# A change to a kernel

A Trainium2 kernel in raw Bass. Each change is traced through the code before it is run; then its result is given, and at the end why.

## The inputs

From the reference program:

~~~python
kernel_name = 'mk_prb_d1_jaxref_r8_2dfa84'
_drawn_inputs = setup_inputs
def setup_inputs(seed: int=0):
    np.random.seed(seed)
    _w = jnp.asarray
    def _L0_attn_setup():
        import jax, jax.numpy as jnp
        import numpy as np
        D_INNER, DT_RANK, D_STATE = (256, 64, 16)
        B_SZ, L = (2, 128)
        key = jax.random.key(seed)
        ks = jax.random.split(key, 4)
        x = jax.random.normal(ks[0], (B_SZ, L, D_INNER), dtype=jnp.float32)
        W_xproj = jax.random.normal(ks[1], (DT_RANK + 2 * D_STATE, D_INNER), dtype=jnp.float32) * (1.0 / np.sqrt(D_INNER))
        W_dt = jax.random.normal(ks[2], (D_INNER, DT_RANK), dtype=jnp.float32) * (1.0 / np.sqrt(DT_RANK))
        b_dt = jax.random.normal(ks[3], (D_INNER,), dtype=jnp.float32) * 0.01
        A_log = jnp.log(jnp.broadcast_to(jnp.arange(1, D_STATE + 1, dtype=jnp.float32), (D_INNER, D_STATE)))
        D = jnp.ones((D_INNER,), dtype=jnp.float32)
        return {'x': x, 'W_xproj': W_xproj, 'W_dt': W_dt, 'b_dt': b_dt, 'A_log': A_log, 'D': D}
    _L0_attn_in = _L0_attn_setup()
    def _L0_ffn_setup():
        import jax, jax.numpy as jnp
        import numpy as np
        B, S, H = (2, 128, 256)
        E, K = (8, 2)
        F = 176
        FS = 704
        NORM_TOPK = False
        def _swiglu(x, wg, wu, wd):
            return jax.nn.silu(x @ wg) * (x @ wu) @ wd
        key = jax.random.key(seed)
        ks = jax.random.split(key, 9)
        s = 0.02
        return {'hidden_states': jax.random.normal(ks[0], (B, S, H), dtype=jnp.float32), 'Wr': jax.random.normal(ks[1], (H, E), dtype=jnp.float32) * s, 'Wg': jax.random.normal(ks[2], (E, H, F), dtype=jnp.float32) * s, 'Wu': jax.random.normal(ks[3], (E, H, F), dtype=jnp.float32) * s, 'Wd': jax.random.normal(ks[4], (E, F, H), dtype=jnp.float32) * s, 'Sg': jax.random.normal(ks[5], (H, FS), dtype=jnp.float32) * s, 'Su': jax.random.normal(ks[6], (H, FS), dtype=jnp.float32) * s, 'Sd': jax.random.normal(ks[7], (FS, H), dtype=jnp.float32) * s, 'Wsg': jax.random.normal(ks[8], (H, 1), dtype=jnp.float32) * s}
    _L0_ffn_in = _L0_ffn_setup()
    _d = {'L0_attn_x': _L0_attn_in['x'], 'L0_attn_W_xproj': _L0_attn_in['W_xproj'], 'L0_attn_W_dt': _L0_attn_in['W_dt'], 'L0_attn_b_dt': _L0_attn_in['b_dt'], 'L0_attn_A_log': _L0_attn_in['A_log'], 'L0_attn_D': _L0_attn_in['D'], 'L0_ffn_Wr': _L0_ffn_in['Wr'], 'L0_ffn_Wg': _L0_ffn_in['Wg'], 'L0_ffn_Wu': _L0_ffn_in['Wu'], 'L0_ffn_Wd': _L0_ffn_in['Wd'], 'L0_ffn_Sg': _L0_ffn_in['Sg'], 'L0_ffn_Su': _L0_ffn_in['Su'], 'L0_ffn_Sd': _L0_ffn_in['Sd'], 'L0_ffn_Wsg': _L0_ffn_in['Wsg']}
    _x0 = _d['L0_attn_x']
    _d['L0_attn_x'] = jax.random.normal(jax.random.fold_in(jax.random.key(seed), 1), (2, 512, 256), dtype=_x0.dtype)
    del _x0
    return _d
def setup_inputs(seed=0):
    import zlib
    import numpy as np
    out = dict(_drawn_inputs(seed))
    spreads = {'L0_attn_D': (1.0, 0.6)}
    factors = {'L0_attn_b_dt': 36.513,
     'L0_ffn_Wr': 8.0,
     'L0_ffn_Wg': 8.0,
     'L0_ffn_Wu': 8.0,
     'L0_ffn_Wd': 8.0,
     'L0_ffn_Sg': 8.0,
     'L0_ffn_Su': 8.0,
     'L0_ffn_Sd': 8.0,
     'L0_ffn_Wsg': 8.0}
    for name, (base, spread) in spreads.items():
        noise = np.random.default_rng([zlib.crc32(name.encode()), seed]).standard_normal(out[name].shape)
        drawn = base * np.exp(spread * noise) if base else spread * noise
        out[name] = jnp.asarray(drawn.astype(out[name].dtype))
    for name, factor in factors.items():
        out[name] = (out[name] * factor).astype(out[name].dtype)
    return out
~~~

## The kernel

This version passes the check below. Parts that the changes do not touch are left out, as marked.

~~~python
from contextlib import ExitStack
import concourse.bass as bass
from concourse import mybir
ALU = mybir.AluOpType
ACT = mybir.ActivationFunctionType
AX = mybir.AxisListType
F32 = mybir.dt.float32
F32R = mybir.dt.float32r
BF16 = mybir.dt.bfloat16
P = 128
NB = 2
L = 512
H = 256
KC = H // P
TB = L // P
NT = NB * TB
R = 64
N = 16
E = 8
FE = 176
FS = 704
F = FS + E * FE
# ... lines 23 to 34 stand in the diff
            return ctx.enter_context(nc.sbuf_tensor(name, shape, dt))
        def sem(name):
            return ctx.enter_context(nc.semaphore(name))
        def sems(name, n):
            return [sem(f"{name}{k}") for k in range(n)]
        ps = ctx.enter_context(nc.psum_tensor("ps", [P, 8, 512], F32))
        xt = sb("xt", [P, NT, H])
        xn = sb("xn", [P, NT, H])
        yacc = sb("yacc", [P, NT, H])
        xnT = sb("xnT", [P, KC, NB * L])
        xh = sb("xh", [P, KC, NB * L], F32R)
        xl = sb("xl", [P, KC, NB * L], F32R)
        delta = sb("delta", [P, KC, NB * L])
        u = sb("u", [P, KC, NB * L])
        soft = sb("soft", [P, KC, NB * L])
# ... lines 50 to 56 stand in the diff
        A = sb("A", [P, KC * N])
        dd = sb("dd", [P, KC, P])
        warm = sb("warm", [P, L], BF16)
        con = sb("con", [P, P + E * E])
        ident = con[:, 0:P]
        lower = con[:, P:P + E * E].rearrange("p (a b) -> p a b", a=E)
        sel = sb("sel", [SK, N * P + F], BF16)
        stats = sb("stats", [P, NT, 6])
        mv = sb("mv", [P, NT, 2])
        ve = sb("ve", [P, NT])
        sd = sb("sd", [P, NT])
# ... lines 68 to 74 stand in the diff
        rsum = sb("rsum", [P, NT, 2])
        pr = sb("pr", [P, NT, E])
        beats = sb("beats", [P, TB, E, E])
# ... lines 78 to 89 stand in the diff
        th = sb("th", [P, 2, L])
        us = sb("us", [P, 2, L])
        cb = sb("cb", [P, 2, L])
        ag = sb("ag", [P, 2, L])
        hid = sb("hid", [P, 2, L])
        wg_r = sb("wg_r", [P, 2, 2, KC, P])
        wg_h = sb("wg_h", [P, 2, 2, KC, P], F32R)
# ... lines 97 to 110 stand in the diff
        xn_dve = sem("xn_dve")
        xn_act = sem("xn_act")
        xnT_ps = sem("xnT_ps")
        xnT_ready = sems("xnT_ready", KC)
        xh_ready = sem("xh_ready")
        xl_ready = sem("xl_ready")
        sm_ps = sem("sm_ps")
# ... lines 118 to 131 stand in the diff
        A_exp = sem("A_exp")
        A_ready = sem("A_ready")
        lg_ready = sem("lg_ready")
# ... lines 135 to 144 stand in the diff
        c_ps = sem("c_ps")
        c_copied = sem("c_copied")
        dA_ready = sem("dA_ready")
        scanned = sem("scanned")
        hT_ready = sem("hT_ready")
        y_added = sem("y_added")
        wh_ready = sem("wh_ready")
        wl_first = sems("wl_first", 2)
# ... lines 153 to 155 left out
        tanh_ready = sem("tanh_ready")
        us_ready = sem("us_ready")
        ag_ready = sem("ag_ready")
        q_ready = sem("q_ready")
        hid_ready = sem("hid_ready")
# ... lines 161 to 167 stand in the diff
            return slice(TB * b, TB * b + TB)
        def tokens(b):
            return slice(L * b, L * b + L)
        def state(b, n0, i):
            return N * b + n0 + 2 * i
# ... lines 173 to 194 left out
        def _(sp):
            xv = x.rearrange("(t p) d -> p t d", p=P)
            ov = out.rearrange("(t p) d -> p t d", p=P)
            sp.dma_start(xt[:, tiles(0), :], xv[:, tiles(0), :]).then_inc(x_in[0], 16)
# ... lines 199 to 205 stand in the diff
                if b == 0 and n0 in (2, 3):
                    sp.wait_ge(wl_first[slot], 1)
                elif not (b == 0 and n0 < 2):
                    sp.wait_ge(wl_ready, m - 3)
                if n0 == N:
                    sp.dma_start(wg_r[:, slot, :, :, 0:TAIL], wgu_tail).then_inc(wg_in[slot], 16)
                else:
                    src = wgu[bass.ds(n0 + 2 * i, 1)].rearrange("a p g k f -> (a p) g k f")
                    sp.dma_start(wg_r[:, slot, :, :, :], src).then_inc(wg_in[slot], 16)
            def load_down(b, n0, i):
                m, slot = chunk(b, n0, i), chunk_slot(b, n0)
                if not (b == 0 and n0 < 2):
                    sp.wait_ge(down_done, m - 1)
                if n0 == N:
                    sp.dma_start(wd_r[0:TAIL, slot, :], wd[N * P:F, :]).then_inc(wd_in[slot], 16)
                else:
                    sp.dma_start(wd_r[:, slot, :], wd[bass.ds((n0 + 2 * i) * P, P), :]).then_inc(wd_in[slot], 16)
            def store(b):
                for k in range(2):
                    t = slice(TB * b + 2 * k, TB * b + 2 * k + 2)
                    sp.wait_ge(y_final, 2 * b + k + 1)
                    sp.dma_start(ov[:, t, :], yacc[:, t, :]).then_inc(stored, 16)
            load_gate_up(0, 0, 0)
            sp.dma_start(xt[:, tiles(1), :], xv[:, tiles(1), :]).then_inc(x_in[1], 16)
            for b in range(NB):
# ... lines 231 to 237 left out
                with sp.Fori(0, N // 2 - 2) as i:
# ... lines 239 to 242 left out
                load_down(b, N - 1, 0)
            load_down(NB - 1, N, 0)
            for b in range(NB):
                store(b)
# ... lines 247 to 257 stand in the diff
                pool.tensor_tensor(xl[:, :, c], xnT[:, :, c], xh[:, :, c].bitcast(F32), ALU.subtract)\
                    .then_inc(xl_ready, 1)
            def low_w(n0):
# ... lines 261 to 270 stand in the diff
                pool.wait_ge(b_copied, s + 1)
# ... lines 272 to 278 stand in the diff
            def weigh(b, n0, i):
                m, slot, r = chunk(b, n0, i), chunk_slot(b, n0), rows_of(n0)
                pool.wait_ge(us_ready, m + 1)
                pool.wait_ge(c_copied, m + 1)
                pool.tensor_tensor(us[0:r, slot, :], us[0:r, slot, :], cb[0:r, slot, :], ALU.mult)\
                    .then_inc(q_ready, 1)
            def hidden(b, n0, i):
                m, slot, r = chunk(b, n0, i), chunk_slot(b, n0), rows_of(n0)
                pool.wait_ge(q_ready, m + 1)
                pool.wait_ge(ag_ready, m + 1)
                if not (b == 0 and n0 < 2):
                    pool.wait_ge(down_done, m - 1)
                pool.tensor_tensor(hid[0:r, slot, :], ag[0:r, slot, :], us[0:r, slot, :], ALU.mult)\
# ... lines 292 to 336 stand in the diff
                act.wait_ge(xnT_ps, b + 1)
                act.activation(xnT[:, 1, tokens(b)], ps[:, TURNED[b] + 1, :], ACT.Copy).then_inc(xnT_ready[1], 1)
            def low_rank(b):
                act.wait_ge(dtr_ps, b + 1)
                act.activation(dtr[:, b, :], ps[0:R, LOW[b], :], ACT.Copy).then_inc(dtr_ready, 1)
            def high_x(b):
# ... lines 343 to 354 stand in the diff
                act.wait_ge(wg_in[slot], 16 * chunk_use(b, n0, i))
                if not (b == 0 and n0 < 2):
# ... lines 357 to 364 stand in the diff
                c = soft[:, :, tokens(b)]
# ... lines 366 to 374 stand in the diff
            def b_copy(b, n0, i):
                s = state(b, n0, i)
                act.wait_ge(b_ps, s + 1)
                if not (b == 0 and n0 < 2):
                    act.wait_ge(bx_ready, s - 1)
                act.activation(bb[:, n0 % 2, :], ps[:, UB, :], ACT.Copy).then_inc(b_copied, 1)
# ... lines 381 to 387 stand in the diff
                    act.wait_ge(scanned, KC * (s - 1) + kc + 1)
                n = n0 + 2 * i
                act.activation(ps[:, DA + kc, :], delta[:, kc, tokens(b)], ACT.Exp,
                               scale=A[:, bass.ds(kc * N + n, 1)]).then_inc(dA_ready, 1)
            def c_copy(b, n0, i):
# ... lines 393 to 396 left out
                act.activation(cb[0:r, slot, :], ps[0:r, UB, :], ACT.Copy).then_inc(c_copied, 1)
            def halve_up(b, n0, i):
# ... lines 399 to 402 left out
                act.activation(us[0:r, slot, :], ps[0:r, UB, :], ACT.Copy, scale=0.5).then_inc(us_ready, 1)
            def tanh(b, n0, i):
                m, slot, r = chunk(b, n0, i), chunk_slot(b, n0), rows_of(n0)
                act.wait_ge(g_ready, m + 1)
                if not (b == 0 and n0 < 2):
                    act.wait_ge(ag_ready, m - 1)
                act.activation(th[0:r, slot, :], ps[0:r, GB, :], ACT.Tanh, scale=0.5).then_inc(tanh_ready, 1)
            def step(b, n0, i):
# ... lines 411 to 424 left out
                tanh(b, n0, i)
                if scans:
                    b_copy(nb, nn, i)
                    decay(nb, nn, i, 1)
# ... lines 429 to 468 stand in the diff
        def _(dve):
            chain = [0]
            def link(ins):
                chain[0] += 1
                ins.then_inc(dve_chain, 1)
                dve.wait_ge(dve_chain, chain[0])
            def moments(b):
                t = tiles(b)
                dve.wait_ge(x_in[b], 16)
                for k in range(TB * b, TB * b + TB):
                    last = dve.bn_stats(stats[:, k, :], xt[:, k, :])
                link(last)
                for k in range(TB * b, TB * b + TB):
                    last = dve.bn_aggr(mv[:, k, :], stats[:, k, :])
                link(last)
                dve.tensor_scalar(ve[:, t], mv[:, t, 1], EPS, None, ALU.add).then_inc(ve_ready, 1)
            def roots(b):
                t = tiles(b)
                dve.wait_ge(sd_ready, b + 1)
                link(dve.reciprocal(rs[:, t], sd[:, t]))
                link(dve.tensor_tensor(rt[:, t], rs[:, t], rs[:, t], ALU.mult))
                link(dve.tensor_tensor(rt[:, t], rt[:, t], ve[:, t], ALU.mult))
                link(dve.tensor_scalar(rt[:, t], rt[:, t], -0.5, 1.5, ALU.mult, ALU.add))
# ... lines 492 to 528 stand in the diff
                                  ALU.subtract)
                dve.tensor_scalar(lg[:, t, E], sm[:, t, SM_G], -1.0, 80.0, ALU.mult, ALU.min).then_inc(lg_ready, 1)
            def route(b):
                t = tiles(b)
                dve.wait_ge(eg_ready, b + 1)
# ... lines 534 to 540 stand in the diff
                own = pr[:, t, :, None].to_broadcast([P, TB, E, E])
                dve.tensor_tensor(beats[:, :, :, :], other, own, ALU.is_gt)
                link(dve.tensor_tensor(ties[:, :, :, :], other, own, ALU.is_equal))
                link(dve.tensor_tensor(ties[:, :, :, :], ties[:, :, :, :],
# ... lines 545 to 554 stand in the diff
                dve.wait_ge(wh_ready, m + 1)
                dve.tensor_tensor(wg_l[:, slot, :, :, w], wg_r[:, slot, :, :, w],
                                  wg_h[:, slot, :, :, w].bitcast(F32), ALU.subtract).then_inc(wl_ready, 1)
            def scan(b, n0, i):
# ... lines 559 to 562 left out
                for kc in range(KC):
                    dve.wait_ge(dA_ready, KC * s + kc + 1)
                    dve.tensor_tensor_scan(h[:, slot, kc, :], ps[:, DA + kc, :], bx[:, slot, kc, :], 0.0,
                                           ALU.mult, ALU.add).then_inc(scanned, 1)
            def add_y(b, n0, i):
# ... lines 568 to 573 left out
                for j in range(TB):
                    t = TB * b + j
                    last = dve.scalar_tensor_tensor(yacc[:, t, :], hT[:, j, :], sm[:, t, bass.ds(SM_C + n, 1)],
                                                    before[:, t, :], ALU.mult, ALU.add)
                last.then_inc(y_added, 1)
            def silu(b, n0, i):
                m, slot, r = chunk(b, n0, i), chunk_slot(b, n0), rows_of(n0)
                dve.wait_ge(tanh_ready, m + 1)
                if not (b == 0 and n0 < 2):
                    dve.wait_ge(hid_ready, m - 1)
                dve.scalar_tensor_tensor(ag[0:r, slot, :], th[0:r, slot, :], 1.0, ps[0:r, GB, :],
                                         ALU.add, ALU.mult).then_inc(ag_ready, 1)
            def finish(b):
                dve.wait_ge(y_added, N * (b + 1))
                dve.wait_ge(down_done, (N + 1) * (b + 1))
                for k in range(2):
                    t = slice(TB * b + 2 * k, TB * b + 2 * k + 2)
                    dve.tensor_tensor(yacc[:, t, :], yacc[:, t, :], acc[:, 2 * k:2 * k + 2, :], ALU.add)\
                       .then_inc(y_final, 1)
            def step(b, n0, i):
# ... lines 594 to 599 left out
                    add_y(b, n0 - 1, i)
                if nb < NB:
                    low_w(nb, nn, i)
                silu(b, n0, i)
# ... lines 604 to 648 stand in the diff
        @block.tensor
# ... lines 650 to 659 stand in the diff
                last.then_inc(xnT_ps, 1)
            def low_rank(b):
                for kc in range(KC):
                    pe.wait_ge(xnT_ready[kc], b + 1)
# ... lines 664 to 705 stand in the diff
                pe.wait_ge(scanned, KC * (s + 1))
                if b == 0 and n0 == 0:
                    pe.wait_ge(z_pos, KC * NB)
                else:
                    pe.wait_ge(y_added, s)
                for j in range(TB):
                    for kc in range(KC):
                        last = pe.transpose(hT[:, j, kc * P:(kc + 1) * P], h[:, slot, kc, j * P:(j + 1) * P], ident)
                last.then_inc(hT_ready, 1)
            def project(b, n0, which):
                slot = chunk_slot(b, n0)
                bank, done = ((GB, g_ready), (UB, u_ready))[which]
                c = tokens(b)
                for kc in range(KC):
                    for k, (w, xs) in enumerate(((wg_h, xh), (wg_h, xl), (wg_l, xh))):
                        last = pe.matmul(ps[:, bank, :], w[:, slot, which, kc, :], xs[:, kc, c],
                                         start=kc == 0 and k == 0, stop=kc == KC - 1 and k == 2)
                last.then_inc(done, 1)
            def skip(b):
                if b:
# ... lines 726 to 734 stand in the diff
                                  dd[:, kc, :], start=kc == 0 and j % 2 == 0, stop=True, skip_group_check=True)
            def down(b, n0, i):
                m, slot, r = chunk(b, n0, i), chunk_slot(b, n0), rows_of(n0)
                pe.wait_ge(hid_ready, m + 1)
                pe.wait_ge(wd_in[slot], 16 * chunk_use(b, n0, i))
                for j in range(TB):
                    last = pe.matmul(acc[:, j, :], hid[0:r, slot, j * P:(j + 1) * P], wd_r[0:r, slot, :],
                                     start=False, stop=True, skip_group_check=True)
                last.then_inc(down_done, 1)
            def up_gate(b, n0, i):
                m, slot = chunk(b, n0, i), chunk_slot(b, n0)
                if n0 == 0:
                    pe.wait_ge(xl_ready, b + 1)
                if b == 0 and n0 < 2:
                    pe.wait_ge(wl_first[slot], 1)
# ... lines 750 to 756 stand in the diff
                m = chunk(b, n0, i)
                nb, nn = after(b, n0)
                scans = nn < N and nb < NB
                if not (b == 0 and n0 == 0):
# ... lines 761 to 765 left out
                    if n0 > 0:
                        if b and n0 == 1:
                            skip(b)
# ... lines 769 to 773 left out
                            pe.wait_ge(b_copied, state(nb, nn, i) + 1)
                        spread_c(nb, nn, i)
                if n0 < N:
                    turn_h(b, n0, i)
# ... lines 778 to 785 stand in the diff
            pe.wait_ge(warm_ready, 1)
            wake(WARM)
            pe.wait_ge(con_in, 16)
            turn_x(0)
            wake(3)
# ... lines 791 to 820 stand in the diff
def kernel(L0_attn_x, L0_attn_W_xproj, L0_attn_W_dt, L0_attn_b_dt, L0_attn_A_log, L0_attn_D, L0_ffn_Wr,
           L0_ffn_Wg, L0_ffn_Wu, L0_ffn_Wd, L0_ffn_Sg, L0_ffn_Su, L0_ffn_Sd, L0_ffn_Wsg):
    import ml_dtypes
    import numpy as np
    import concourse.bacc as bacc
    from concourse.bass_utils import run_bass_kernel_spmd
    def f(a):
        return np.asarray(a)
    wx = f(L0_attn_W_xproj)
    gate = np.concatenate([f(L0_ffn_Sg), f(L0_ffn_Wg).transpose(1, 0, 2).reshape(H, E * FE)], axis=1)
    up = np.concatenate([f(L0_ffn_Su), f(L0_ffn_Wu).transpose(1, 0, 2).reshape(H, E * FE)], axis=1)
    gu = np.stack([gate, up]).reshape(2, KC, P, F).transpose(2, 0, 1, 3)
    consts = np.concatenate([np.eye(P, dtype=np.float32),
# ... lines 834 to 849 stand in the diff
        "dskip": f(L0_attn_D).reshape(KC, P).T,
        "consts": consts,
        "selectors": selectors,
    }
    arrays = {k: np.ascontiguousarray(v) for k, v in arrays.items()}
# ... lines 855 to 857 left out
    args["out"] = nc.dram_tensor("out", (NB * L, H), F32, kind="ExternalOutput").ap()
    build(nc, **args)
    r = run_bass_kernel_spmd(nc, [arrays], core_ids=[0])
    return r.results[0]["out"].reshape(NB, L, H)
~~~

## The check

Each version is built for the chip and then run in the instruction-level simulator with its race detector on. The run must end, and the outputs must be finite and agree with the reference within bounds. A version can fail by a data race, a semaphore race, a deadlock, NaN or inf, wrong values, a read of memory that it has not written, or a refusal by the build. The simulator fills memory that was never written with NaN and refuses most reads of bytes that still belong to an earlier tile. The race detector takes semaphore waits and drains, with what follows from them, as order. Queue order serves between TensorE's matmuls and transposes, except in the row-tile case below; on another engine it does not order a compute instruction's write after an earlier compute instruction's read, whatever the distance. It also counts as data races, when nothing orders them, two engines on one PSUM bank and 32-partition quadrant, reads included; two matmuls from different row tiles of one tiling mode into one bank and quadrant; and two Pool instructions in which different Q7 cores both read or both write the same 16 partitions, the cores being counted from each operand's start partition. A wait on an engine's compute instruction covers its earlier compute instructions. Most reads of SBUF or PSUM bytes last written under another tensor's name are refused, padding included.

## Change 1, to the kernel above

~~~diff
--- before.py
+++ after.py
@@ -23,12 +23,13 @@
 TAIL = F - N * P
 TOPK = 2
 EPS = 1e-5
-SM_R, SM_G, SM_C, SM, SMP = 0, E, E + 1, E + 1 + N, 32
+SM_R, SM_G, SM_C, SM_B, SM, SMP = 0, E, E + 1, E + 1 + N, E + 1 + 2 * N, 64
 PARTS, STP = 3, 32
+ROW_B, ROWS = 1 + E, 1 + E + N
 SK = PARTS * STP
 WARM = 16
 DA, HT, GB, UB, ACC = 0, 2, 4, 5, 6
-def build(nc, x, wgu, wgu_tail, wd, wsm, wdel, wb, wdt, bdt, alog, dskip, consts, selectors, out):
+def build(nc, x, wgu, wgu_tail, wd, wsm, wdel, wdt, bdt, alog, dskip, consts, selectors, out):
     ctx = ExitStack()
     with ctx:
         def sb(name, shape, dt=F32):
@@ -50,7 +51,6 @@
         dtr = sb("dtr", [R, NB, L])
         wsm_s = sb("wsm_s", [P, KC, SM])
         wdel_s = sb("wdel_s", [P, KC, R])
-        wb_s = sb("wb_s", [P, KC, SK])
         wdt_s = sb("wdt_s", [R, KC, P])
         bdt_s = sb("bdt_s", [P, KC])
         dsk_s = sb("dsk_s", [P, KC])
@@ -68,7 +68,7 @@
         rs = sb("rs", [P, NT])
         rt = sb("rt", [P, NT])
         nm = sb("nm", [P, NT])
-        sm = sb("sm", [P, NT, SM])
+        sm = sb("sm", [P, NT, SM_B])
         rmx = sb("rmx", [P, NT])
         lg = sb("lg", [P, NT, E + 1])
         eg = sb("eg", [P, NT, E + 1])
@@ -78,12 +78,8 @@
         ties = sb("ties", [P, TB, E, E])
         rank = sb("rank", [P, TB, E])
         zt = sb("zt", [P, NT, PARTS, STP])
-        raw = sb("raw", [SK, NB, 2, L])
-        stack = sb("stack", [SK, NB, 2, L], BF16)
-        mid = sb("mid", [SK, L], BF16)
-        rest = sb("rest", [SK, L])
-        mid_b = sb("mid_b", [SK, L], BF16)
-        rest_b = sb("rest_b", [SK, L])
+        zh = sb("zh", [P, TB, ROWS], BF16)
+        stack = sb("stack", [SK, 1 + NB, L], BF16)
         bb = sb("bb", [P, 2, L])
         bx = sb("bx", [P, 2, KC, L])
         h = sb("h", [P, 2, KC, L])
@@ -97,14 +93,13 @@
         wg_l = sb("wg_l", [P, 2, 2, KC, P], F32R)
         wd_r = sb("wd_r", [P, 2, H])
         x_in = sems("x_in", NB)
-        con_in, wsm_in, wdel_in, wb_in, wdt_in = map(sem, ("con_in", "wsm_in", "wdel_in", "wb_in", "wdt_in"))
+        con_in, wsm_in, wdel_in, wdt_in = map(sem, ("con_in", "wsm_in", "wdel_in", "wdt_in"))
         bdt_in, alog_in, dsk_in, sel_in = map(sem, ("bdt_in", "alog_in", "dsk_in", "sel_in"))
         wg_in = sems("wg_in", 2)
         wd_in = sems("wd_in", 2)
         stored = sem("stored")
         dve_chain = sem("dve_chain")
         act_chain = sem("act_chain")
-        pool_chain = sem("pool_chain")
         ve_ready = sem("ve_ready")
         sd_ready = sem("sd_ready")
         nm_ready = sem("nm_ready")
@@ -118,14 +113,13 @@
         dtr_ps = sem("dtr_ps")
         dtr_first = sem("dtr_first")
         dtr_ready = sem("dtr_ready")
-        rb_ps = sem("rb_ps")
-        rb_ready = sem("rb_ready")
         z_ps = sem("z_ps")
         z_abs = sem("z_abs")
         z_pos = sem("z_pos")
         soft_ready = sem("soft_ready")
         delta_ready = sem("delta_ready")
-        u_written = sems("u_written", NB)
+        u_pool = sem("u_pool")
+        u_dve = sem("u_dve")
         dd_ready = sem("dd_ready")
         warm_ready = sem("warm_ready")
         zt_zero = sem("zt_zero")
@@ -135,10 +129,8 @@
         eg_ready = sem("eg_ready")
         zt_ready = sem("zt_ready")
         zt_ps = sem("zt_ps")
-        rc_ready = sem("rc_ready")
         sm_copied = sem("sm_copied")
-        stack_b = sem("stack_b")
-        stack_c = sem("stack_c")
+        stack_ready = sem("stack_ready")
         b_ps = sem("b_ps")
         b_copied = sem("b_copied")
         bx_ready = sem("bx_ready")
@@ -161,7 +153,9 @@
         down_done = sem("down_done")
         y_final = sem("y_final")
         TURNED, FULL = (0, HT), (0, HT)
-        LOW, SMALL, RAWB = (GB, HT), (UB, ACC + 1), (ACC, ACC)
+        LOW, SMALL = (GB, HT), (UB, HT + 1)
+        TURNED_PARTS = (ACC + 1, GB, GB)
+        STACK_B, STACK_C = (0, 2), (1, 2)
         hT = ps[:, HT:HT + 2, :].rearrange("p a (j d) -> p (a j) d", d=H)
         acc = ps[:, ACC:ACC + 2, :].rearrange("p a (j d) -> p (a j) d", d=H)
         def tiles(b):
@@ -199,7 +193,6 @@
             sp.dma_start(con[:, :], consts).then_inc(con_in, 16)
             sp.dma_start(wdel_s[:, :, :], wdel).then_inc(wdel_in, 16)
             sp.dma_start(wsm_s[:, :, :], wsm).then_inc(wsm_in, 16)
-            sp.dma_start(wb_s[:, :, :], wb).then_inc(wb_in, 16)
             sp.dma_start(wdt_s[:, :, :], wdt).then_inc(wdt_in, 16)
             def load_gate_up(b, n0, i):
                 m, slot = chunk(b, n0, i), chunk_slot(b, n0)
@@ -247,11 +240,6 @@
             sp.wait_ge(stored, 16 * 2 * NB)
         @block.gpsimd
         def _(pool):
-            chain = [0]
-            def link(ins):
-                chain[0] += 1
-                ins.then_inc(pool_chain, 1)
-                pool.wait_ge(pool_chain, chain[0])
             def low_x(b):
                 c = tokens(b)
                 pool.wait_ge(xh_ready, b + 1)
@@ -261,10 +249,10 @@
                 pool.wait_ge(wh_ready, n0 + 1)
                 pool.tensor_tensor(wg_l[:, n0, :, :, :], wg_r[:, n0, :, :, :],
                                    wg_h[:, n0, :, :, :].bitcast(F32), ALU.subtract).then_inc(wl_first[n0], 1)
-            def drift(b):
+            def drift(b, kcs):
                 c = tokens(b)
-                pool.wait_ge(delta_ready, b + 1)
-                pool.tensor_tensor(u[:, :, c], delta[:, :, c], xnT[:, :, c], ALU.mult).then_inc(u_written[b], 1)
+                pool.wait_ge(delta_ready, KC * b + kcs.stop)
+                pool.tensor_tensor(u[:, kcs, c], delta[:, kcs, c], xnT[:, kcs, c], ALU.mult).then_inc(u_pool, 1)
             def drive(b, n0, i):
                 s = state(b, n0, i)
                 slot = n0 % 2
@@ -272,7 +260,8 @@
                 if not (b == 0 and n0 < 2):
                     pool.wait_ge(scanned, KC * (s - 1))
                 if n0 == 0:
-                    pool.wait_ge(u_written[b], 1)
+                    pool.wait_ge(u_pool, b + 1)
+                    pool.wait_ge(u_dve, 1)
                 bs = bb[:, slot, :]
                 pool.tensor_tensor(bx[:, slot, :, :], u[:, :, tokens(b)],
                                    bs[:, None, :].to_broadcast([P, KC, L]), ALU.mult).then_inc(bx_ready, 1)
@@ -292,45 +281,40 @@
                     .then_inc(hid_ready, 1)
             def step(b, n0, i):
                 nb, nn = after(b, n0)
-                weigh(b, n0, i)
+                weighs_first = not (b == 0 and n0 == 0)
+                if weighs_first:
+                    weigh(b, n0, i)
                 if nn < N and nb < NB:
                     drive(nb, nn, i)
+                if not weighs_first:
+                    weigh(b, n0, i)
                 hidden(b, n0, i)
             def between(b, n0):
                 if b + 1 < NB and n0 == 1:
                     low_x(b + 1)
                 if b + 1 < NB and n0 == N - 2:
-                    drift(b + 1)
-            def cut_b():
-                r, s = raw[:, 0, 0, :], stack[:, 0, 0, :]
-                link(pool.tensor_copy(s, r))
-                link(pool.tensor_tensor(rest_b[:, :], r, s, ALU.subtract))
-                link(pool.tensor_copy(mid_b[:, :], rest_b[:, :]))
-                link(pool.tensor_copy(s[STP:2 * STP, :], mid_b[STP:2 * STP, :]))
-                pool.tensor_tensor(s[2 * STP:SK, :], rest_b[2 * STP:SK, :], mid_b[2 * STP:SK, :], ALU.subtract)\
-                    .then_inc(stack_b, 1)
-                pool.wait_ge(stack_b, 1)
+                    drift(b + 1, slice(0, KC))
             pool.memset(warm[:, :], 0.0).then_inc(warm_ready, 1)
             pool.memset(zt[:, :, :, :], 0.0).then_inc(zt_zero, 1)
             low_w(0)
             low_x(0)
-            pool.wait_ge(rb_ready, 1)
-            cut_b()
             low_w(1)
+            drift(0, slice(0, 1))
             drive(0, 0, 0)
             for b in range(NB):
                 steps(pool, b, step, between)
         @block.scalar
         def _(act):
+            act.dma_start(sel[:, :], selectors).then_inc(sel_in, 16)
             act.dma_start(A[:, :], alog).then_inc(alog_in, 16)
             act.dma_start(bdt_s[:, :], bdt).then_inc(bdt_in, 16)
             act.dma_start(dsk_s[:, :], dskip).then_inc(dsk_in, 16)
             def root(b):
                 act.wait_ge(ve_ready, b + 1)
                 act.activation(sd[:, tiles(b)], ve[:, tiles(b)], ACT.Sqrt).then_inc(sd_ready, 1)
-            def normalise(b):
-                act.wait_ge(nm_ready, b + 1)
-                for t in range(TB * b + 2, TB * b + 4):
+            def normalise():
+                act.wait_ge(nm_ready, 1)
+                for t in range(2, 4):
                     act.activation(xn[:, t, :], xt[:, t, :], ACT.Identity, bias=nm[:, t:t + 1], scale=rs[:, t:t + 1])\
                        .then_inc(xn_act, 1)
             def turned_x(b):
@@ -343,12 +327,9 @@
                 for kc in range(KC):
                     act.wait_ge(xnT_ready[kc], b + 1)
                 act.activation(xh[:, :, tokens(b)], xnT[:, :, tokens(b)], ACT.Copy).then_inc(xh_ready, 1)
-            def raw_b(b):
-                act.wait_ge(rb_ps, b + 1)
-                act.activation(raw[:, b, 0, :], ps[0:SK, RAWB[b], :], ACT.Copy).then_inc(rb_ready, 1)
-            def raw_c(b, bank):
-                act.wait_ge(zt_ps, b + 1)
-                act.activation(raw[:, b, 1, :], ps[0:SK, bank, :], ACT.Copy).then_inc(rc_ready, 1)
+            def make_stack(k):
+                act.wait_ge(zt_ps, k + 1)
+                act.activation(stack[:, k, :], ps[0:SK, TURNED_PARTS[k], :], ACT.Copy).then_inc(stack_ready, 1)
             def high_w(b, n0, i):
                 m, slot = chunk(b, n0, i), chunk_slot(b, n0)
                 w = slice(0, rows_of(n0))
@@ -357,8 +338,8 @@
                     act.wait_ge(g_ready, m - 1)
                 act.activation(wg_h[:, slot, :, :, w], wg_r[:, slot, :, :, w], ACT.Copy).then_inc(wh_ready, 1)
             def soft_abs(b):
-                act.wait_ge(z_ps, b + 1)
                 for kc in range(KC):
+                    act.wait_ge(z_ps, KC * b + kc + 1)
                     act.activation(soft[:, kc, tokens(b)], ps[:, FULL[b] + kc, :], ACT.Abs,
                                    bias=bdt_s[:, kc:kc + 1]).then_inc(z_abs, 1)
             def soft_exp(b):
@@ -366,9 +347,10 @@
                 act.wait_ge(z_abs, KC * (b + 1))
                 act.activation(c, c, ACT.Exp, scale=-1.0).then_inc(act_chain, 1)
             def soft_log(b):
-                c = soft[:, :, tokens(b)]
                 act.wait_ge(act_chain, b + 1)
-                act.activation(c, c, ACT.Ln, bias=1.0).then_inc(soft_ready, 1)
+                for kc in range(KC):
+                    c = soft[:, kc, tokens(b)]
+                    act.activation(c, c, ACT.Ln, bias=1.0).then_inc(soft_ready, 1)
             def router_exp(b):
                 act.wait_ge(lg_ready, b + 1)
                 act.activation(eg[:, tiles(b), :], lg[:, tiles(b), :], ACT.Exp).then_inc(eg_ready, 1)
@@ -381,7 +363,7 @@
             def decay(b, n0, i, kc):
                 s = state(b, n0, i)
                 if n0 == 0:
-                    act.wait_ge(delta_ready, b + 1)
+                    act.wait_ge(delta_ready, KC * b + kc + 1)
                 if b == 0 and n0 == 0:
                     act.wait_ge(A_ready, 1)
                 else:
@@ -429,40 +411,38 @@
                 if nb < NB:
                     c_copy(nb, nn, i)
             def between(b, n0):
+                if b + 1 < NB and n0 == 0:
+                    soft_abs(b + 1)
+                    soft_exp(b + 1)
                 if b + 1 < NB and n0 == 1:
                     router_exp(b + 1)
                 if b + 1 < NB and n0 == N - 2:
                     soft_log(b + 1)
-                    raw_c(b + 1, GB)
+                    make_stack(2)
             root(0)
             high_w(0, 0, 0)
-            normalise(0)
-            root(1)
+            normalise()
             turned_x(0)
             high_x(0)
             high_w(0, 1, 0)
-            act.dma_start(sel[:, :], selectors).then_inc(sel_in, 16)
-            raw_b(0)
+            root(1)
             act.wait_ge(alog_in, 16)
             act.activation(A[:, :], A[:, :], ACT.Exp).then_inc(A_exp, 1)
-            router_exp(0)
             act.wait_ge(bdt_in, 16)
             soft_abs(0)
             soft_exp(0)
+            router_exp(0)
             soft_log(0)
-            normalise(1)
+            make_stack(0)
             halve_up(0, 0, 0)
+            turned_x(1)
             tanh(0, 0, 0)
-            turned_x(1)
             b_copy(0, 0, 0)
             for kc in range(KC):
                 decay(0, 0, 0, kc)
-            raw_c(0, ACC)
+            high_x(1)
             low_rank(1)
-            raw_b(1)
-            high_x(1)
-            soft_abs(1)
-            soft_exp(1)
+            make_stack(1)
             for b in range(NB):
                 steps(act, b, step, between)
         @block.vector
@@ -492,37 +472,37 @@
                 link(dve.tensor_tensor(rs[:, t], rs[:, t], rt[:, t], ALU.mult))
                 dve.scalar_tensor_tensor(nm[:, t], mv[:, t, 0], -1.0, rs[:, t], ALU.mult, ALU.mult)\
                    .then_inc(nm_ready, 1)
-            def normalise(b):
-                for k in range(TB * b, TB * b + 2):
+            def normalise(b, count):
+                for k in range(TB * b, TB * b + count):
                     dve.tensor_scalar(xn[:, k, :], xt[:, k, :], mv[:, k, 0:1], rs[:, k:k + 1],
                                       ALU.subtract, ALU.mult).then_inc(xn_dve, 1)
             def turned_x(b):
                 dve.wait_ge(xnT_ps, b + 1)
                 dve.tensor_copy(xnT[:, 0, tokens(b)], ps[:, TURNED[b], :]).then_inc(xnT_ready[0], 1)
-            def cut(b, which, done):
-                r, s = raw[:, b, which, :], stack[:, b, which, :]
-                link(dve.tensor_copy(s, r))
-                link(dve.tensor_tensor(rest[:, :], r, s, ALU.subtract))
-                link(dve.tensor_copy(mid[:, :], rest[:, :]))
-                dve.tensor_copy(s[STP:2 * STP, :], mid[STP:2 * STP, :])
-                dve.tensor_tensor(s[2 * STP:SK, :], rest[2 * STP:SK, :], mid[2 * STP:SK, :], ALU.subtract)\
-                   .then_inc(done, 1)
-                dve.wait_ge(done, b + 1)
+            def parts(b, rows):
+                t, w = tiles(b), rows.stop - rows.start
+                link(dve.tensor_copy(zh[:, :, 0:w], zt[:, t, 0, rows]))
+                link(dve.tensor_tensor(zt[:, t, 1, rows], zt[:, t, 0, rows], zh[:, :, 0:w], ALU.subtract))
+                link(dve.tensor_copy(zh[:, :, 0:w], zt[:, t, 1, rows]))
+                dve.tensor_tensor(zt[:, t, 2, rows], zt[:, t, 1, rows], zh[:, :, 0:w], ALU.subtract)\
+                   .then_inc(zt_ready, 1)
             def positive(b):
                 for kc in range(KC):
                     dve.wait_ge(z_abs, KC * b + kc + 1)
                     dve.tensor_scalar(delta[:, kc, tokens(b)], ps[:, FULL[b] + kc, :], bdt_s[:, kc:kc + 1], 0.0,
                                       ALU.add, ALU.max).then_inc(z_pos, 1)
             def make_delta(b):
-                c = tokens(b)
-                dve.wait_ge(soft_ready, b + 1)
-                dve.wait_ge(z_pos, KC * (b + 1))
-                dve.tensor_tensor(delta[:, :, c], delta[:, :, c], soft[:, :, c], ALU.add).then_inc(delta_ready, 1)
+                for kc in range(KC):
+                    c = delta[:, kc, tokens(b)]
+                    dve.wait_ge(soft_ready, KC * b + kc + 1)
+                    dve.wait_ge(z_pos, KC * b + kc + 1)
+                    dve.tensor_tensor(c, c, soft[:, kc, tokens(b)], ALU.add).then_inc(delta_ready, 1)
             def logits(b):
                 t = tiles(b)
                 dve.wait_ge(sm_ps, TB * (b + 1))
-                dve.tensor_copy(sm[:, t, :], ps[:, SMALL[b], 0:TB * SMP]
-                                .rearrange("p (t c) -> p t c", c=SMP)[:, :, 0:SM]).then_inc(sm_copied, 1)
+                small = ps[:, SMALL[b], 0:TB * SMP].rearrange("p (t c) -> p t c", c=SMP)
+                dve.tensor_copy(zt[:, t, 0, ROW_B:ROWS], small[:, :, SM_B:SM])
+                dve.tensor_copy(sm[:, t, :], small[:, :, 0:SM_B]).then_inc(sm_copied, 1)
                 dve.wait_ge(sm_copied, b + 1)
                 link(dve.tensor_reduce(rmx[:, t], sm[:, t, SM_R:SM_R + E], AX.X, ALU.max))
                 dve.tensor_tensor(lg[:, t, 0:E], sm[:, t, SM_R:SM_R + E], rmx[:, t, None].to_broadcast([P, TB, E]),
@@ -534,7 +514,9 @@
                 dve.tensor_reduce(rsum[:, t, 0], eg[:, t, 0:E], AX.X, ALU.add)
                 link(dve.tensor_scalar(rsum[:, t, 1], eg[:, t, E], 1.0, None, ALU.add))
                 link(dve.reciprocal(rsum[:, t, :], rsum[:, t, :]))
-                dve.tensor_copy(zt[:, t, :, 0], rsum[:, t, 1:2].to_broadcast([P, TB, PARTS]))
+                if b == 0:
+                    dve.wait_ge(zt_ps, 1)
+                dve.tensor_copy(zt[:, t, 0, 0], rsum[:, t, 1])
                 link(dve.tensor_tensor(pr[:, t, :], eg[:, t, 0:E], rsum[:, t, 0:1].to_broadcast([P, TB, E]),
                                        ALU.mult))
                 other = pr[:, t, None, :].to_broadcast([P, TB, E, E])
@@ -545,10 +527,9 @@
                                        lower[:, None, :, :].to_broadcast([P, TB, E, E]), ALU.mult))
                 link(dve.tensor_tensor(beats[:, :, :, :], beats[:, :, :, :], ties[:, :, :, :], ALU.add))
                 link(dve.tensor_reduce(rank[:, :, :], beats[:, :, :, :], AX.X, ALU.add))
-                link(dve.scalar_tensor_tensor(pr[:, t, :], rank[:, :, :], float(TOPK), pr[:, t, :],
+                link(dve.scalar_tensor_tensor(zt[:, t, 0, 1:1 + E], rank[:, :, :], float(TOPK), pr[:, t, :],
                                               ALU.is_lt, ALU.mult))
-                dve.tensor_copy(zt[:, t, :, 1:1 + E], pr[:, t, None, :].to_broadcast([P, TB, PARTS, E]))\
-                   .then_inc(zt_ready, 1)
+                parts(b, slice(0, ROWS) if b else slice(0, ROW_B))
             def low_w(b, n0, i):
                 m, slot = chunk(b, n0, i), chunk_slot(b, n0)
                 w = slice(0, rows_of(n0))
@@ -604,45 +585,40 @@
             def between(b, n0):
                 if b and n0 == 0:
                     finish(b - 1)
+                if b + 1 < NB and n0 == 0:
+                    positive(b + 1)
                 if b + 1 < NB and n0 == N - 2:
-                    dve.wait_ge(rb_ready, b + 2)
-                    cut(b + 1, 0, stack_b)
                     route(b + 1)
                     make_delta(b + 1)
-                if b + 1 < NB and n0 == N - 1:
-                    dve.wait_ge(rc_ready, b + 2)
-                    cut(b + 1, 1, stack_c)
             moments(0)
             roots(0)
-            normalise(0)
+            normalise(0, 2)
+            turned_x(0)
             moments(1)
-            turned_x(0)
             dve.wait_ge(dtr_ps, 1)
             dve.tensor_copy(dtr[:, 0, :], ps[0:R, LOW[0], :]).then_inc(dtr_first, 1)
-            logits(0)
             roots(1)
-            normalise(1)
+            normalise(1, TB)
             dve.wait_ge(A_exp, 1)
             dve.tensor_scalar(A[:, :], A[:, :], -1.0, None, ALU.mult).then_inc(A_ready, 1)
             dve.wait_ge(zt_zero, 1)
-            dve.wait_ge(con_in, 16)
-            route(0)
+            logits(0)
+            parts(0, slice(ROW_B, ROWS))
             dve.wait_ge(bdt_in, 16)
             positive(0)
             make_delta(0)
-            dve.wait_ge(delta_ready, 1)
-            dve.tensor_tensor(u[:, :, tokens(0)], delta[:, :, tokens(0)], xnT[:, :, tokens(0)], ALU.mult)\
-               .then_inc(u_written[0], 1)
+            dve.wait_ge(delta_ready, KC)
+            dve.tensor_tensor(u[:, 1, tokens(0)], delta[:, 1, tokens(0)], xnT[:, 1, tokens(0)], ALU.mult)\
+               .then_inc(u_dve, 1)
             turned_x(1)
-            silu(0, 0, 0)
-            dve.wait_ge(rc_ready, 1)
-            cut(0, 1, stack_c)
-            logits(1)
-            positive(1)
+            dve.wait_ge(con_in, 16)
             dve.wait_ge(dsk_in, 16)
             for kc in range(KC):
                 last = dve.tensor_scalar(dd[:, kc, :], ident, dsk_s[:, kc:kc + 1], None, ALU.mult)
             last.then_inc(dd_ready, 1)
+            silu(0, 0, 0)
+            route(0)
+            logits(1)
             for b in range(NB):
                 steps(dve, b, step, between)
             finish(NB - 1)
@@ -650,10 +626,10 @@
         def _(pe):
             def turn_x(b):
                 for j in range(TB):
-                    if j < 2:
+                    if b == 0 and j >= 2:
+                        pe.wait_ge(xn_act, j - 1)
+                    else:
                         pe.wait_ge(xn_dve, 2 * b + j + 1)
-                    else:
-                        pe.wait_ge(xn_act, 2 * b + j - 1)
                     for kc in range(KC):
                         last = pe.transpose(ps[:, TURNED[b] + kc, j * P:(j + 1) * P],
                                             xn[:, TB * b + j, kc * P:(kc + 1) * P], ident)
@@ -664,42 +640,36 @@
                     last = pe.matmul(ps[0:R, LOW[b], :], wdel_s[:, kc, :], xnT[:, kc, tokens(b)],
                                      start=kc == 0, stop=kc == KC - 1)
                 last.then_inc(dtr_ps, 1)
-            def raw_b(b):
-                if b:
-                    pe.wait_ge(rb_ready, b)
-                for kc in range(KC):
-                    last = pe.matmul(ps[0:SK, RAWB[b], :], wb_s[:, kc, :], xnT[:, kc, tokens(b)],
-                                     start=kc == 0, stop=kc == KC - 1)
-                last.then_inc(rb_ps, 1)
             def full_rank(b):
                 pe.wait_ge(dtr_ready if b else dtr_first, 1)
                 for kc in range(KC):
-                    last = pe.matmul(ps[:, FULL[b] + kc, :], wdt_s[:, kc, :], dtr[:, b, :], start=True, stop=True)
-                last.then_inc(z_ps, 1)
-            def small(b):
-                for j in range(TB):
+                    pe.matmul(ps[:, FULL[b] + kc, :], wdt_s[:, kc, :], dtr[:, b, :], start=True, stop=True)\
+                      .then_inc(z_ps, 1)
+            def small(b, first, stop):
+                for j in range(first, stop):
                     t = TB * b + j
                     for kc in range(KC):
                         last = pe.matmul(ps[:, SMALL[b], SMP * j:SMP * j + SM], xnT[:, kc, t * P:(t + 1) * P],
                                          wsm_s[:, kc, :], start=kc == 0, stop=kc == KC - 1)
                     last.then_inc(sm_ps, 1)
-            def turn_weights(b, bank):
-                pe.wait_ge(zt_ready, b + 1)
+            def turn_parts(k):
+                b = (0, 0, 1)[k]
+                pe.wait_ge(zt_ready, k + 1)
                 for j in range(TB):
-                    last = pe.transpose(ps[0:SK, bank, j * P:(j + 1) * P],
+                    last = pe.transpose(ps[0:SK, TURNED_PARTS[k], j * P:(j + 1) * P],
                                         zt[:, TB * b + j, :, :].rearrange("p a c -> p (a c)"), ident)
                 last.then_inc(zt_ps, 1)
             def spread_b(b, n0, i):
                 n = n0 + 2 * i
                 if n0 == 0:
-                    pe.wait_ge(stack_b, b + 1)
-                pe.matmul(ps[:, UB, :], sel[:, bass.ds(n * P, P)], stack[:, b, 0, :],
+                    pe.wait_ge(stack_ready, STACK_B[b] + 1)
+                pe.matmul(ps[:, UB, :], sel[:, bass.ds(n * P, P)], stack[:, STACK_B[b], :],
                           start=True, stop=True).then_inc(b_ps, 1)
             def spread_c(b, n0, i):
                 n, r = n0 + 2 * i, rows_of(n0)
                 if n0 == 0:
-                    pe.wait_ge(stack_c, b + 1)
-                pe.matmul(ps[0:r, UB, :], sel[:, bass.ds(N * P + n * P, r)], stack[:, b, 1, :],
+                    pe.wait_ge(stack_ready, STACK_C[b] + 1)
+                pe.matmul(ps[0:r, UB, :], sel[:, bass.ds(N * P + n * P, r)], stack[:, STACK_C[b], :],
                           start=True, stop=True).then_inc(c_ps, 1)
             def turn_h(b, n0, i):
                 s, slot = state(b, n0, i), n0 % 2
@@ -726,9 +696,7 @@
                     pe.wait_ge(y_final, 2 * b)
                 else:
                     pe.wait_ge(dd_ready, 1)
-                    pe.wait_ge(rb_ready, NB)
-                    pe.wait_ge(rc_ready, 1)
-                    pe.wait_ge(sm_copied, NB)
+                    pe.wait_ge(stack_ready, 1)
                 for j in range(TB):
                     for kc in range(KC):
                         pe.matmul(acc[:, j, kc * P:(kc + 1) * P], xnT[:, kc, (TB * b + j) * P:(TB * b + j + 1) * P],
@@ -750,7 +718,9 @@
                 else:
                     pe.wait_ge(wl_ready, m - 1)
                 project(b, n0, 1)
-                if not (b == 0 and n0 == 0):
+                if b == 0 and n0 == 0:
+                    turn_parts(0)
+                else:
                     pe.wait_ge(ag_ready, m)
                 project(b, n0, 0)
             def step(b, n0, i):
@@ -778,8 +748,8 @@
             def between(b, n0):
                 if b + 1 < NB and n0 == N - 2:
                     pe.wait_ge(ag_ready, chunk(b, n0, 0) + 1)
-                    turn_weights(b + 1, GB)
-                    pe.wait_ge(rc_ready, b + 2)
+                    turn_parts(2)
+                    pe.wait_ge(stack_ready, 3)
             def wake(count):
                 for k in range(count):
                     pe.matmul(ps[:, ACC + 1, :], warm[:, 0:P], warm[:, :], start=True, stop=True)
@@ -791,30 +761,29 @@
             pe.wait_ge(wdel_in, 16)
             low_rank(0)
             pe.wait_ge(wsm_in, 16)
-            small(0)
-            pe.wait_ge(wb_in, 16)
-            raw_b(0)
+            small(0, 0, 2)
             pe.wait_ge(wdt_in, 16)
             full_rank(0)
+            small(0, 2, TB)
+            turn_x(1)
             pe.wait_ge(sm_copied, 1)
             up_gate(0, 0, 0)
-            turn_x(1)
             pe.wait_ge(sel_in, 16)
             pe.wait_ge(us_ready, 1)
             spread_b(0, 0, 0)
-            turn_weights(0, ACC)
             low_rank(1)
-            small(1)
+            small(1, 0, TB)
+            skip(0)
             pe.wait_ge(b_copied, 1)
             spread_b(0, 1, 0)
-            pe.wait_ge(rc_ready, 1)
-            raw_b(1)
-            full_rank(1)
+            pe.wait_ge(ag_ready, 1)
+            turn_parts(1)
             pe.wait_ge(b_copied, 2)
             spread_c(0, 0, 0)
             pe.wait_ge(c_copied, 1)
             spread_c(0, 1, 0)
-            skip(0)
+            pe.wait_ge(sm_copied, 2)
+            full_rank(1)
             for b in range(NB):
                 steps(pe, b, step, between)
             down(NB - 1, N, 0)
@@ -834,16 +803,15 @@
                              np.tile(np.tril(np.ones((E, E), np.float32), -1).reshape(1, E * E), (P, 1))], axis=1)
     unit = np.arange(F)
     owner = np.where(unit < FS, 0, 1 + (unit - FS) // FE)
-    picked = np.concatenate([np.repeat(np.arange(N), P), owner])
+    picked = np.concatenate([np.repeat(ROW_B + np.arange(N), P), owner])
     selectors = (np.arange(SK)[:, None] % STP == picked[None, :]).astype(ml_dtypes.bfloat16)
     arrays = {
         "x": f(L0_attn_x).reshape(NB * L, H),
         "wgu": gu[..., :N * P].reshape(P, 2, KC, N, P).transpose(3, 0, 1, 2, 4),
         "wgu_tail": gu[..., N * P:],
         "wd": np.concatenate([f(L0_ffn_Sd), f(L0_ffn_Wd).reshape(E * FE, H)], axis=0),
-        "wsm": np.concatenate([f(L0_ffn_Wr), f(L0_ffn_Wsg), wx[R + N:].T], axis=1).reshape(KC, P, SM).transpose(1, 0, 2),
+        "wsm": np.concatenate([f(L0_ffn_Wr), f(L0_ffn_Wsg), wx[R + N:].T, wx[R:R + N].T], axis=1).reshape(KC, P, SM).transpose(1, 0, 2),
         "wdel": wx[:R].T.reshape(KC, P, R).transpose(1, 0, 2),
-        "wb": np.tile(wx[R:], (PARTS, 1)).T.reshape(KC, P, SK).transpose(1, 0, 2),
         "wdt": f(L0_attn_W_dt).T.reshape(R, KC, P),
         "bdt": f(L0_attn_b_dt).reshape(KC, P).T,
         "alog": f(L0_attn_A_log).reshape(KC, P, N).transpose(1, 0, 2).reshape(P, KC * N),
~~~

### Trace

1. The hunks in order.
- Constants: `SM_B` added, `SM` becomes 41, `SMP` 64, `ROW_B` 9, `ROWS` 25; `wb` leaves the signature.
- Buffers: `wb_s`, `raw`, `mid`, `rest`, `mid_b`, `rest_b` go; `zh` comes; `stack` is `[96, 3, 512]`; `sm` narrows to 25 columns.
- Semaphores: `wb_in`, `pool_chain`, `rb_ps`, `rb_ready`, `rc_ready`, `stack_b`, `stack_c` and `u_written` go; `u_pool`, `u_dve`, `stack_ready` come.
- Banks: `SMALL = (5, 3)`, `TURNED_PARTS = (7, 4, 4)`.
- SP: the `wb` load goes.
- Pool: `cut_b` goes, `drift` takes `kcs`, `weigh` moves behind `drive` in step (0,0).
- Act: `sel` DMA first, `make_stack`, per-`kc` softplus, `soft_abs(1)` moves to between(0,0).
- DVE: `parts` replaces `cut`; all four batch-1 tiles are normalised here; `positive(1)` moves to between(0,0).
- PE: `raw_b` goes, `small` is split, `turn_parts` added, startup reordered.
- Host: the `wsm` and `selectors` layouts change.

2. Do columns agree? `wsm` is 8 router, 1 shared gate, 16 C, 16 B: 41. B sits at 25:41 = `SM_B:SM` and is copied to `zt` rows 9:25; C sits at 9:25, inside `sm`. `picked` uses `ROW_B + n` for B and 0..8 for owners, modulo 32. Four tokens at stride 64 use 256 of 512 columns. The layouts agree.

3. Is all of `zt` written before a transpose? Pool clears it; `dve.wait_ge(zt_zero, 1)` precedes `logits(0)`. Cells 25:32 stay zero. `turn_parts(0)` sees rows 0:9 zero and B rows in three parts. Every byte is written.

4. Do the three parts sum to the value? Part 0 stays fp32, part 1 is part 0 minus its bf16, part 2 repeats that. Act's copy into bf16 `stack` rounds each, so the sum restores the value to about 24 bits, provided both roundings match. A mismatch would cost only a bf16 step of a rare tie. The selector then sums rows c, c+32, c+64.

5. DVE chain inside `parts`: the three first instructions are linked. In `logits`, the copy to `zt` has no increment, but `dve.wait_ge(sm_copied, b + 1)` waits on the next DVE instruction, which covers it. The last reader of `zh` in `parts(0, 9:25)` is followed by links in `route(0)` before `zh` is written again. `zt[:, t, 0, 0]` is followed by links before `parts` reads it.

6. Can `route(0)` overwrite `zt` under PE's first transpose? `if b == 0: dve.wait_ge(zt_ps, 1)` stands before the first write of rows 0:9. `logits(1)` writes tiles 4..7, while `turn_parts(0)` and `turn_parts(1)` read tiles 0..3. Counts of `zt_ready` run 1 (B0), 2 (weights 0), 3 (batch 1), matching `k + 1`.

7. Bank 7: `wake` writes it, then `turn_parts(0)` in TensorE order; Act reads it at `zt_ps` 1. `skip(0)` writes it after `pe.wait_ge(stack_ready, 1)`. Bank 6 has no earlier user now.

8. Bank 4: low_rank(0), whose reader is covered by `dtr_first` in `full_rank(0)`; gate project (0,0); tanh and silu read. `pe.wait_ge(ag_ready, 1)` precedes `turn_parts(1)`, and silu had waited `tanh_ready`. Act's `make_stack(1)` reads it; `spread_c(0, 0, 0)` waits `stack_ready` 2 before any later gate project. For `turn_parts(2)`: `ag_ready` before, `stack_ready` 3 after.

9. Bank 5: `small(0)` halves, then `sm_copied` 1 before project; `us_ready` 1 before `spread_b(0,0)`; `b_copied` 1, 2 and `c_copied` 1 separate the rest.

10. Banks 2 and 3: `turn_x(1)` writes, DVE reads 2, Act reads 3. `low_rank(1)` waits `xnT_ready[0]` 2 before its first write to bank 2, then `xnT_ready[1]` 2, so `small(1)` in bank 3 is covered. `full_rank(1)` waits `sm_copied` 2 and `dtr_ready` 1. Then `turn_h(0,0)` waits `z_pos` 4, and each `positive` waited `z_abs`, so Act's reads are covered too.

11. Banks 0 and 1: `full_rank(0)` follows `dtr_first` after both `xnT_ready`. `z_ps` is now per `kc`: Act reads bank 0 while PE writes bank 1, separate banks. `decay(0,0,kc)` waits `delta_ready` `kc + 1`; all of `positive(0)` lies earlier on DVE, and it waited Act's reads.

12. Counts: `xn_dve` reaches 2 then 6; `turn_x(1)` waits 3..6. `xn_act` gives 1, 2, wanted for j = 2, 3. `delta_ready`: 2 per batch; Pool's drift waits 1, then 4. `soft_ready` 1..4. `u_pool` reaches 1, 2 and `u_dve` 1 before each batch's first `drive`.

13. Does DVE's `u[:, 1]` read `xnT[:, 1]`, written by Act, under an order? DVE waited `dtr_ps` 1, and PE had waited `xnT_ready[1]`. Pool's half follows `delta_ready`, behind DVE's `turned_x(0)`.

14. Startup deadlock? Act reaches `root(1)` needing only `moments(1)`, which stands on DVE after `turned_x(0)`. PE's `turn_x(1)` then gets `xn_dve` 6. `logits(0)` needs `sm_ps` 4, issued before that. `make_stack(0)` needs PE past project 1 and `zt_ready` 1, which DVE gives before `positive(0)`. `skip(0)` needs `dd_ready`, after `make_delta(0)`, whose `soft_log` precedes `make_stack(0)`. `turn_parts(1)` needs `route(0)`, whose `eg_ready` and `zt_ps` 1 came earlier. Act's `b_copy(0,1)` is past `make_stack(1)`, and PE wants `b_copied` 2 only after `turn_parts(1)`. No cycle.

15. Pool step (0,0): `drive(0,1)` wants `b_copied` 2, given before `spread_c(0,0)`; `weigh` then wants `c_copied` 1. The new order matches PE's.

16. Could between(0,0) come too late? PE's `turn_h(0,0)` waits `z_pos` 4, which needs Act and DVE to finish step (0,0). Those bodies are partly left out. The printed parts need `spread_b(0,1)`, both `spread_c`, `dA_ready`, `bx_ready`, all produced before `turn_h(0,0)`; `add_y` is for `n0 - 1`. No printed line there needs a later PE instruction.

17. Batch 1: `router_exp(1)` at between 1, `route(1)` and `make_delta(1)` at N-2, `make_stack(2)` after `soft_log(1)`. PE holds `zt_ready` 3, then `stack_ready` 3. DVE waits on neither, so this chain runs through. `lower` and `ident` are covered by `con_in` ahead of `dd` and `route(0)`.

18. Operands: the fp32 transpose of `[128, 96]` into `[96, 128]` of PSUM writes the input dtype, as the Trainium skill's PSUM page allows. Pool touches no PSUM. SBUF shrinks overall.

19. Weighing: no fault found. The riskiest new access is `turn_parts(1)` in the gate bank, closed by `ag_ready` 1 before it and `stack_ready` 2 after. Remaining doubt lies in the unseen step bodies against the moved `positive(1)`. The forecast is a pass.

Verdict before the run: it passes the check (chance of passing: 86 in 100).

### Result

The version passed the check.

## Why change 1 passed

A near version deadlocked:

~~~text
DeadlockException: Deadlock detected!
simulate(): machine quiescent with 10 timeline(s) still parked — deadlock:
  Core 0: PE waits for DVE, DVE waits for ACT, ACT waits for PE.
  The program has branches, so an instruction said to be still to come may never run.
  Core 0: PE is stuck at I-1482 (EventSemaphore, just before kernel.py:648): sm_copied (Sem147) is 1 and must be >= 2. DVE I-965 (TensorCopy, kernel.py:504) would add 1, but comes 12 instructions after I-946, where DVE is stuck.
[cut]
~~~

From that version to this one:

~~~diff
--- before.py
+++ after.py
@@ -485,5 +485,6 @@
                 link(dve.tensor_tensor(zt[:, t, 1, rows], zt[:, t, 0, rows], zh[:, :, 0:w], ALU.subtract))
                 link(dve.tensor_copy(zh[:, :, 0:w], zt[:, t, 1, rows]))
-                link(dve.tensor_tensor(zt[:, t, 2, rows], zt[:, t, 1, rows], zh[:, :, 0:w], ALU.subtract))
+                dve.tensor_tensor(zt[:, t, 2, rows], zt[:, t, 1, rows], zh[:, :, 0:w], ALU.subtract)\
+                   .then_inc(zt_ready, 1)
             def positive(b):
                 for kc in range(KC):
@@ -530,5 +531,4 @@
                                               ALU.is_lt, ALU.mult))
                 parts(b, slice(0, ROWS) if b else slice(0, ROW_B))
-                dve.nop().then_inc(zt_ready, 1)
             def low_w(b, n0, i):
                 m, slot = chunk(b, n0, i), chunk_slot(b, n0)
@@ -588,6 +588,4 @@
                 if b + 1 < NB and n0 == 0:
                     positive(b + 1)
-                if b + 1 < NB and n0 == 1:
-                    logits(b + 1)
                 if b + 1 < NB and n0 == N - 2:
                     route(b + 1)
@@ -607,5 +605,4 @@
             logits(0)
             parts(0, slice(ROW_B, ROWS))
-            dve.nop().then_inc(zt_ready, 1)
             dve.wait_ge(bdt_in, 16)
             positive(0)
@@ -622,4 +619,5 @@
             silu(0, 0, 0)
             route(0)
+            logits(1)
             for b in range(NB):
                 steps(dve, b, step, between)
~~~

The cycle could most easily have closed at `pe.wait_ge(sm_copied, 2)`, which PE meets in its startup before `full_rank(1)`. The second `sm_copied` comes from `logits(1)`. Here that stands after `route(0)`, before DVE's first `steps`. It needs `sm_ps` 8, and PE issues `small(1, 0, TB)` ahead of its wait. So `sm_copied` reaches 2, `full_rank(1)` runs, and only then do `soft_abs(1)` and `positive(1)`, in between(0,0), need `z_ps` and `z_abs`.

The near version ran `logits(b + 1)` at `n0 == 1`, after `positive(b + 1)` at `n0 == 0`. `positive(1)` waits on `z_abs` from Act's `soft_abs(1)`, which waits on `z_ps` from `full_rank(1)`, which stood behind PE's `sm_copied` wait. The message shows that loop: "PE waits for DVE, DVE waits for ACT, ACT waits for PE". PE is held with `sm_copied` at 1 of 2, and DVE's I-965, which would add 1, comes 12 instructions after the stuck I-946. The message does not name the semaphores DVE and Act wait on; `z_abs` and `z_ps` are the likely ones.

The rule comes from the code and the message: each queue stops at its wait, so a producer behind that wait cannot release it.

On a chip. No chip run of this version is shown, and a pass in the simulator leaves that open.

The trace in hindsight. The forecast was right. Steps 10 and 14 decided it, but step 14 closes with "No cycle" without placing `logits(1)`, and step 10 notes the `sm_copied` 2 wait without asking where DVE issues its producer. That order is the real risk, so it was only half closed.

Step 1 is false: "`sm` narrows to 25 columns". The old `SM` was `E + 1 + N` = 25, so the width stays 25.

Step 16 rests partly on left-out step bodies. The pass settles its doubt about the moved `positive(1)` for the simulator.

To carry over. When a startup block and its first loop steps are reordered over several queues, find for each wait the producer's place on its own queue, and check that no earlier wait there depends on work behind the first wait.
